# A change to a kernel

A Trainium2 kernel in Tile for eight cores. Each change is traced through the code before it is run; then its result is given, and at the end why.

## The inputs

From the reference program:

~~~python
kernel_name = 'mk_cond_seq_d2_seqx_r4_7568c9'
~~~

The reference program's inputs, by name, type and shape, before any split over the cores:

~~~text
x: bfloat16 [128, 64, 256]
cond_1024: bfloat16 [128, 256]
L0_cond_mat_qkv_w: bfloat16 [768, 256]
L0_cond_q_bias: bfloat16 [256]
L0_cond_v_bias: bfloat16 [256]
L0_cond_scale_mul: bfloat16 [1, 16, 1, 1]
L0_cond_proj_w: bfloat16 [256, 256]
L0_cond_proj_b: bfloat16 [256]
L0_cond_ada_w: bfloat16 [1536, 256]
L0_cond_ada_b: bfloat16 [1536]
L0_cond_fc1_w: bfloat16 [1024, 256]
L0_cond_fc1_b: bfloat16 [1024]
L0_cond_fc2_w: bfloat16 [256, 1024]
L0_cond_fc2_b: bfloat16 [256]
L1_cond_norm_g: bfloat16 [256]
L1_cond_norm_b: bfloat16 [256]
L1_cond_Wq: bfloat16 [256, 256]
L1_cond_bq: bfloat16 [256]
L1_cond_Wk: bfloat16 [256, 256]
L1_cond_bk: bfloat16 [256]
L1_cond_Wv: bfloat16 [256, 256]
L1_cond_bv: bfloat16 [256]
L1_cond_emb_W: bfloat16 [256, 512]
L1_cond_emb_b: bfloat16 [512]
L1_cond_sn_g: bfloat16 [256]
L1_cond_sn_b: bfloat16 [256]
L1_cond_out_W: bfloat16 [256, 256]
L1_cond_out_b: bfloat16 [256]
~~~

## The kernel

This version passes the check below.

~~~python
import math
from contextlib import ExitStack, nullcontext
import concourse.bass as bass
import concourse.tile as tile
from concourse import mybir
from concourse.libnrt import PhysicalAddress, get_dma_mask_from_physical, logical_to_physical_core_id
BF = mybir.dt.bfloat16
F32 = mybir.dt.float32
AF = mybir.ActivationFunctionType
OP = mybir.AluOpType
AX = mybir.AxisListType
ET = mybir.EngineType
NT = 8
ORDER = (
    "88180285218215053121312535230180258411132547182151833152154835232242353455273511"
    "21536224517411243163343182846351425135444141344641283422322131231342341317514212"
    "18125834124153332421314242233222124452321138412333433422555524435213512432446214"
    "24214424513532423232213422144233423141231146136412312234144216334331344312321241"
    "3441124214141534132433443143343123244444333244434"
)
NCH = 4
TPC = 2
CT = 256
def input_shard_spec():
    ax = ("core_a", "core_b", "hbm")
    return {"x": (ax, None, None), "cond_1024": (ax, None)}
def kernel(tc, ins, outs):
    nc = tc.nc
    out = outs[0]
    V, S, G, PE = nc.vector, nc.scalar, nc.gpsimd, nc.tensor
    groups = [list(range(8))]
    with ExitStack() as es:
        cst = es.enter_context(tc.tile_pool(name="cst", bufs=1))
        wk = es.enter_context(tc.tile_pool(name="wk", bufs=1))
        ps_a = es.enter_context(tc.tile_pool(name="ps_a", bufs=7, space=bass.MemoryType.PSUM))
        ps_b = es.enter_context(tc.tile_pool(name="ps_b", bufs=1, space=bass.MemoryType.PSUM))
        dr = es.enter_context(tc.tile_pool(name="dr", bufs=1, space=bass.MemoryType.DRAM))
        def C(shape, dt, name):
            return cst.tile(shape, dt, name=name)
        def W(shape, dt, name, tag=None, bufs=None):
            return wk.tile(shape, dt, name=name, tag=tag or name, **({"bufs": bufs} if bufs else {}))
        def PA(shape, dt, name):
            return ps_a.tile(shape, dt, name=name, tag="A")
        def PB(shape, dt, name):
            return ps_b.tile(shape, dt, name=name, tag="B")
        S.preload_act_table_set("natural_log_exp_and_others")
        startup = tc.manual_schedule(engines={ET.PE, ET.DVE, ET.Activation, ET.Pool, ET.SP})
        startup.__enter__()
        ident = C([128, 128], BF, "ident")
        G.memset(ident[:], 0.0)
        G.affine_select(out=ident[:], in_=ident[:], compare_op=OP.not_equal, fill=1.0, base=0,
                        pattern=[[-1, 128]], channel_multiplier=1)
        nhalf = C([128, NT], F32, "nhalf")
        G.memset(nhalf[:], -0.5)
        ones = C([128, 256], BF, "ones")
        V.memset(ones[:], 0.0)
        V.memset(ones[0:1, :], 1.0)
        x_sb = C([128, NT, 256], BF, "x_sb")
        xv = ins["x"][:, :, :].rearrange("s l c -> (s l) c").rearrange("(t p) c -> p t c", p=128)
        cond_sb = C([16, 256], BF, "cond_sb")
        adaT = cst.tile([128, 2, 1536], BF, name="adaT", tag="adaT")
        qkvT = C([128, 2, 768], BF, "qkvT")
        projT = C([128, 2, 256], BF, "projT")
        fc1T = C([128, 2, 1024], BF, "fc1T")
        fc2T = C([128, 8, 256], BF, "fc2T")
        ada_w = ins["L0_cond_ada_w"]
        def row(name, n, eng):
            t = C([1, n], BF, "r_" + name)
            eng.dma_start(out=t[:], in_=ins[name][:].unsqueeze(0))
            return t
        nc.scalar.dma_start(out=cond_sb[:], in_=ins["cond_1024"][:, :])
        nc.sync.dma_start(out=x_sb[:, 0:2], in_=xv[:, 0:2])
        nc.sync.dma_start_transpose(out=adaT[:, :, 512:1280], in_=ada_w[512:1280, :])
        nc.sync.dma_start_transpose(out=qkvT[:], in_=ins["L0_cond_mat_qkv_w"][:, :])
        adab = row("L0_cond_ada_b", 1536, nc.scalar)
        qb = row("L0_cond_q_bias", 256, nc.scalar)
        smr = C([1, 16], BF, "smr")
        nc.scalar.dma_start(out=smr[:], in_=ins["L0_cond_scale_mul"][:, :, :, :].rearrange("a h b c -> a (h b c)"))
        nc.sync.dma_start(out=x_sb[:, 2:8], in_=xv[:, 2:8])
        nc.sync.dma_start_transpose(out=adaT[:, :, 0:512], in_=ada_w[0:512, :])
        vbias = row("L0_cond_v_bias", 256, nc.scalar)
        projb = row("L0_cond_proj_b", 256, nc.scalar)
        nc.sync.dma_start_transpose(out=projT[:], in_=ins["L0_cond_proj_w"][:, :])
        nc.sync.dma_start_transpose(out=adaT[:, :, 1280:1536], in_=ada_w[1280:1536, :])
        fc1b = C([1, 1024], BF, "fc1b")
        W1 = C([128, 2, 768], BF, "W1")
        vb_col = C([4, 256], BF, "vb_col")
        bq = C([1, 256], BF, "bq")
        bv = C([1, 256], BF, "bv")
        embW = C([128, 2, 512], BF, "embW")
        embb = C([1, 512], BF, "embb")
        outW = C([128, 2, 256], BF, "outW")
        Gt = C([128, NT, 256], BF, "Gt")
        wz = C([128, 512], BF, "wz")
        V.memset(wz[:], 0.0)
        brow = C([128, 5, 256], BF, "brow")
        V.memset(brow[:], 0.0)
        gblk = C([128, 8], BF, "gblk")
        V.tensor_reduce(out=gblk[:], in_=ident[:].rearrange("p (a b) -> p a b", b=16), axis=AX.X, op=OP.max)
        onehot = C([128, 4, 64], BF, "onehot")
        V.tensor_copy(onehot[:], ident[:, :4].unsqueeze(2).to_broadcast([128, 4, 64]))
        gsum = C([128, 32], BF, "gsum")
        G.memset(gsum[:], 0.0)
        G.tensor_copy(gsum[:, 0:8], gblk[:])
        e16 = C([1, 128], BF, "e16")
        G.memset(e16[:], 0.0)
        selg = C([128, 4, 8], BF, "selg")
        G.tensor_copy(selg[:], ident[:].rearrange("p (j a) -> p j a", a=32)[:, :, 0:8])
        expd = C([128, 4, 128], BF, "expd")
        G.tensor_copy(expd[:].rearrange("p j (a b) -> p j a b", b=16),
                      selg[:].unsqueeze(3).to_broadcast([128, 4, 8, 16]))
        def layer_norm(src, eps, act=False):
            c = 0
            st = W([128, TPC, 6], F32, "st", tag=f"st{c}")
            mv = W([128, TPC, 2], F32, "mv", tag=f"mv{c}")
            for t in range(TPC):
                V.bn_stats(st[:, t], src[:, t])
            for t in range(TPC):
                V.bn_aggr(mv[:, t], st[:, t])
            rs = W([128, TPC], F32, "rs", tag=f"rs{c}")
            ve = W([128, TPC], F32, "ve", tag=f"ve{c}")
            V.tensor_scalar(ve[:], mv[:, :, 1], eps, None, OP.add)
            G.tensor_tensor(rs[:], ve[:], nhalf[:, :TPC], OP.pow)
            xh = W([128, TPC, 256], BF, "xh", tag=f"xh{c}")
            if act:
                nb = W([128, TPC], F32, "nb", tag=f"nb{c}")
                V.scalar_tensor_tensor(nb[:], mv[:, :, 0], -1.0, rs[:], OP.mult, OP.mult)
                for t in range(TPC):
                    S.activation(xh[:, t], src[:, t], AF.Identity, scale=rs[:, t:t + 1], bias=nb[:, t:t + 1])
                return xh
            for t in range(TPC):
                V.tensor_scalar(xh[:, t], src[:, t], mv[:, t, 0:1], rs[:, t:t + 1], OP.subtract, OP.mult)
            return xh
        w = PB([128, 512], F32, "warm")
        for _ in range(8):
            PE.matmul(w[:], lhsT=ident[:], rhs=wz[:], start=True, stop=True)
        ctp = PA([128, 2, 16], BF, "ctp")
        for k in range(2):
            PE.transpose(ctp[:, k], cond_sb[:, 128 * k:128 * k + 128], ident[:16, :16])
        ex = C([128, 32], F32, "ex")
        S.activation(ex[:], ctp[:].rearrange("p a b -> p (a b)"), AF.Exp, scale=-1.0)
        xh0 = layer_norm(x_sb[:, 0:2], 1e-6)
        V.tensor_scalar(ex[:], ex[:], 1.0, None, OP.add)
        V.reciprocal(ex[:], ex[:])
        scT = C([128, 2, 16], BF, "scT")
        V.tensor_tensor(scT[:].rearrange("p a b -> p (a b)"), ex[:], ctp[:].rearrange("p a b -> p (a b)"), OP.mult)
        smp = PB([128, 1], F32, "smp")
        for j in range(2):
            G.tensor_copy(e16[:, 32 * j:32 * j + 8], smr[:, 8 * j:8 * j + 8])
        PE.matmul(smp[:], lhsT=e16[:], rhs=ones[0:1, 0:1], start=True, stop=True)
        lsc = C([128, 1], F32, "lsc")
        V.tensor_scalar(lsc[:], smp[:], float(math.log(100.0)), 10.0 * math.log(2.0), OP.min, OP.add)
        def ada_matmuls(i):
            adp = PB([128, 4, 16], F32, "adp")
            for blk in range(4):
                col = (512, 1024)[blk // 2] + 256 * i + 128 * (blk % 2)
                for k in range(2):
                    PE.matmul(adp[:, blk], lhsT=adaT[:, k, col:col + 128], rhs=scT[:, k], start=(k == 0), stop=False)
                PE.matmul(adp[:, blk], lhsT=adab[:, col:col + 128], rhs=ones[0:1, :16], start=False, stop=True)
            return adp
        def ada_copies(i, adp):
            sc = C([128, 2, 16], BF, f"sc{i}")
            V.tensor_scalar(sc[:], adp[:, 0:2], 1.0, None, OP.add)
            sh = C([128, 2, 16], BF, f"sh{i}")
            V.tensor_copy(sh[:], adp[:, 2:4])
            return sc, sh
        def dense(*specs):
            ts = [cst.tile([128, 2, 16, 64], BF, name=name, tag=tag) for _, name, tag in specs]
            for t, (_, name, _) in zip(ts, specs):
                P_[name] = t[:].rearrange("p k s l -> p k (s l)")
            def fill(c):
                for t, (src, _, _) in zip(ts, specs):
                    G.tensor_copy(t[:, :, 4 * c:4 * c + 4], src[:, :, 4 * c:4 * c + 4].unsqueeze(3).to_broadcast([128, 2, 4, 64]))
            return fill
        sc1, sh1 = ada_copies(0, ada_matmuls(0))
        P_ = {"sc1": sc1, "sh1": sh1}
        def columns(rowt, n, name, dt=F32):
            p = PB([128, n], F32, "colp")
            for k in range(n):
                PE.matmul(p[:, k:k + 1], lhsT=rowt[:, 128 * k:128 * k + 128], rhs=ones[0:1, 0:1], start=True, stop=True)
            t = C([128, n], dt, name)
            V.tensor_copy(t[:], p[:])
            return t
        qbc = columns(qb, 2, "qbc")
        fill1 = dense((sc1[:], "S1", "D0"), (sh1[:], "H1", "D2"))
        def run(gens):
            for g in gens:
                next(g)
            for i in ORDER:
                next(gens["0123456789".index(i)], None)
        def ln(c, src, eps, act=False):
            yield
            st = W([128, TPC, 6], F32, "st", tag=f"st{c}")
            mv = W([128, TPC, 2], F32, "mv", tag=f"mv{c}")
            for t in range(TPC):
                V.bn_stats(st[:, t], src[:, t])
            for t in range(TPC):
                V.bn_aggr(mv[:, t], st[:, t])
            rs = W([128, TPC], F32, "rs", tag=f"rs{c}")
            ve = W([128, TPC], F32, "ve", tag=f"ve{c}")
            V.tensor_scalar(ve[:], mv[:, :, 1], eps, None, OP.add)
            yield
            G.tensor_tensor(rs[:], ve[:], nhalf[:, :TPC], OP.pow)
            xh = W([128, TPC, 256], BF, "xh", tag=f"xh{c}")
            if act:
                yield
                nb = W([128, TPC], F32, "nb", tag=f"nb{c}")
                V.scalar_tensor_tensor(nb[:], mv[:, :, 0], -1.0, rs[:], OP.mult, OP.mult)
                yield
                for t in range(TPC):
                    S.activation(xh[:, t], src[:, t], AF.Identity, scale=rs[:, t:t + 1], bias=nb[:, t:t + 1])
            else:
                yield
                for t in range(TPC):
                    V.tensor_scalar(xh[:, t], src[:, t], mv[:, t, 0:1], rs[:, t:t + 1], OP.subtract, OP.mult)
            return xh
        def transposed(xh):
            tp = PA([128, 2, 256], BF, "tp")
            for t in range(TPC):
                for k in range(2):
                    PE.transpose(tp[:, k, 128 * t:128 * t + 128], xh[:, t, 128 * k:128 * k + 128], ident[:])
            return tp
        def tok(c):
            return slice(CT * c, CT * c + CT)
        x1 = C([128, NT, 256], BF, "x1")
        x2 = C([128, NT, 256], BF, "x2")
        y_out = x1
        state = {}
        Vas = []
        for i in range(NCH):
            va = C([128, TPC, 16, 17], BF, f"va{i}")
            G.memset(va[:, :, :, 16:17], 1.0)
            Vas.append(va)
        def fills(fill):
            for c in range(NCH):
                yield
                fill(c)
        def attn(c, safe):
            cs = slice(2 * c, 2 * c + 2)
            if c == 0 and not safe:
                xh = xh0
            else:
                xh = yield from ln(c, x_sb[:, cs], 1e-6)
            yield
            tp = transposed(xh)
            yield
            xm = W([128, 2, CT], BF, "xm", tag=f"xm{c}")
            V.tensor_tensor(xm[:], tp[:], P_["S1"][:, :, tok(c)], OP.mult)
            V.tensor_tensor(xm[:], xm[:], P_["H1"][:, :, tok(c)], OP.add)
            rs2 = W([128, 2, 2, 2, CT], BF, "rs2", tag=f"A{c}")
            raw, sq = rs2[:, 0], rs2[:, 1]
            for i in range(2):
                yield
                p = PA([128, 2, CT], F32, "qkp")
                for m in range(2):
                    col = 256 * i + 128 * m
                    for k in range(2):
                        PE.matmul(p[:, m], lhsT=qkvT[:, k, col:col + 128], rhs=xm[:, k], start=(k == 0), stop=(k == 1))
                if i == 0:
                    yield
                    for m in range(2):
                        S.activation(raw[:, i, m], p[:, m], AF.Identity, bias=qbc[:, m:m + 1])
                        S.activation(sq[:, i, m], p[:, m], AF.Square, bias=qbc[:, m:m + 1])
                else:
                    yield
                    S.activation(sq[:, i], p[:], AF.Square)
                    S.activation(raw[:, i], p[:], AF.Copy)
            yield
            ssp = PA([128, CT], F32, "ssp")
            for j in range(4):
                PE.matmul(ssp[32 * j:32 * j + 32], lhsT=gsum[:], rhs=sq[:, j // 2, j % 2], start=True, stop=True, tile_position=(0, 32 * j))
            yield
            ssm = W([128, CT], F32, "ssm", tag=f"ssm{c}")
            V.tensor_scalar(ssm[:], ssp[:], 1e-24, None, OP.max)
            yield
            S.activation(ssm[:], ssm[:], AF.Ln, scale=float(2 ** 20))
            rT = W([128, CT], BF, "rT", tag=f"rT{c}")
            S.activation(rT[:], ssm[:], AF.Exp, scale=-0.5, bias=lsc[:])
            yield
            vp = PA([128, TPC, 256], F32, "vp")
            for t in range(TPC):
                for k in range(2):
                    PE.matmul(vp[:, t], lhsT=xm[:, k, 128 * t:128 * t + 128], rhs=qkvT[:, k, 512:768], start=(k == 0), stop=(k == 1))
            yield
            va = Vas[c]
            S.activation(va[:, :, :, 0:16], vp[:].rearrange("p t (h d) -> p t h d", d=16), AF.Copy)
            no2 = W([128, 2, 2, 2, CT], BF, "no2", tag=f"B{c}")
            nrm, odd = no2[:, 0], no2[:, 1]
            for i in range(2):
                yield
                rp = PA([128, 2, CT], F32, "rp")
                for m in range(2):
                    PE.matmul(rp[:, m], lhsT=expd[:, 2 * i + m], rhs=rT[:], start=True, stop=True)
                yield
                V.tensor_tensor(nrm[:, i], raw[:, i], rp[:], OP.mult)
            yield
            nc.sync.dma_start(out=odd[0:112], in_=nrm[16:128])
            srcs = (nrm, odd)
            nm4 = None
            if safe:
                mxr = W([128, TPC, 4, 32], BF, "mxr", bufs=1)
                V.memset(mxr[:], 0.0)
                mx = W([128, 4, TPC, 4], BF, "mx", bufs=1)
                spq = [PA([128, 512], F32, "spq") for _ in range(4)]
                for par in range(2):
                    for m in range(2):
                        for t in range(TPC):
                            for s in range(2):
                                for g in range(4):
                                    o = (t * 4 + m * 2 + par) * 64
                                    a, b = 32 * g, 32 * g + 16
                                    tk = slice(128 * t + 64 * s, 128 * t + 64 * s + 64)
                                    PE.matmul(spq[g][64 * s:64 * s + 64, o:o + 64], lhsT=srcs[par][a:b, 0, m, tk],
                                              rhs=srcs[par][a:b, 1, m, tk], start=True, stop=True, tile_position=(a, 64 * s))
                for g in range(4):
                    V.tensor_reduce(out=mx[:, g], in_=spq[g][:].rearrange("p (t j k) -> p t j k", t=2, k=64),
                                    axis=AX.X, op=OP.max)
                for rg in range(4):
                    for t in range(TPC):
                        V.tensor_copy(mxr[:, t, rg, 0:16].rearrange("p (g j) -> p g j", j=4), mx[:, :, t])
                mtp = PA([128, CT], BF, "mtp")
                for t in range(TPC):
                    PE.transpose(mtp[:, 128 * t:128 * t + 128], mxr[:, t].rearrange("p a b -> p (a b)"), ident[:])
                nm4 = W([128, CT], BF, "nm4", bufs=1)
                V.tensor_scalar(nm4[:], mtp[:], -1.0, None, OP.mult)
            yield
            P = W([128, 4, TPC, 4, 64], BF, "P", tag=f"A{c}")
            sp = [PA([128, 512], F32, "sp") for _ in range(4)]
            for par in range(2):
                for m in range(2):
                    for t in range(TPC):
                        for s in range(2):
                            for g in range(4):
                                j = m * 2 + par
                                o = (t * 4 + j) * 64
                                a, b = 32 * g, 32 * g + 16
                                tk = slice(128 * t + 64 * s, 128 * t + 64 * s + 64)
                                PE.matmul(sp[g][64 * s:64 * s + 64, o:o + 64], lhsT=srcs[par][a:b, 1, m, tk], rhs=srcs[par][a:b, 0, m, tk],
                                          start=True, stop=not safe, tile_position=(a, 64 * s))
                                if safe:
                                    PE.matmul(sp[g][64 * s:64 * s + 64, o:o + 64], lhsT=P_["sel"][a:b, 4 * g + j], rhs=nm4[a:b, tk],
                                              start=False, stop=True, tile_position=(a, 64 * s))
            yield
            for g in range(4):
                S.activation(P[:, g].rearrange("p t j q -> p (t j q)"), sp[g][:], AF.Exp)
            rec = W([128, TPC, 16], F32, "rec", tag=f"rec{c}")
            on = W([128, TPC, 16, 16], BF, "on", tag=f"on{c}")
            for t in range(TPC):
                yield
                o_ = PA([128, 16, 17], F32, "op")
                for hd in range(16):
                    m, g, par = hd // 8, (hd % 8) // 2, hd % 2
                    for s in range(2):
                        PE.matmul(o_[64 * s:64 * s + 64, hd], lhsT=P[64 * s:64 * s + 64, g, t, m * 2 + par], rhs=va[64 * s:64 * s + 64, t, hd],
                                  start=True, stop=True, tile_position=(64 * s, 64 * s))
                yield
                V.reciprocal(rec[:, t], o_[:, :, 16])
                V.tensor_tensor(on[:, t], o_[:, :, 0:16], rec[:, t].unsqueeze(2).to_broadcast([128, 16, 16]), OP.mult)
            yield
            tp2 = transposed(on[:].rearrange("p t h d -> p t (h d)"))
            yield
            oT = W([128, 2, CT], BF, "oT", tag=f"oT{c}")
            S.activation(oT[:], tp2[:], AF.Copy)
            yield
            pp = PA([128, TPC, 256], F32, "pp")
            for t in range(TPC):
                for k in range(2):
                    PE.matmul(pp[:, t], lhsT=oT[:, k, 128 * t:128 * t + 128], rhs=projT[:, k], start=(k == 0), stop=False)
                PE.matmul(pp[:, t], lhsT=ones[:, :128], rhs=brow[:, 0], start=False, stop=True)
            yield
            tt = W([128, TPC, 256], BF, "tt", tag=f"tt{c}")
            V.tensor_tensor(tt[:], pp[:], P_["Gam"][:, cs, 0:256], OP.mult)
            V.tensor_tensor(x1[:, cs], tt[:], x_sb[:, cs], OP.add)
        def ffn(c, safe):
            cs = slice(2 * c, 2 * c + 2)
            xh = yield from ln(c, x1[:, cs], 1e-6)
            yield
            tp = transposed(xh)
            yield
            xm = W([128, 2, CT], BF, "xm", tag=f"xm{c}")
            V.tensor_tensor(xm[:], tp[:], P_["S2"][:, :, tok(c)], OP.mult)
            V.tensor_tensor(xm[:], xm[:], P_["H2"][:, :, tok(c)], OP.add)
            hT = W([128, 8, CT], BF, "hT", tag=f"B{c}")
            for q in range(4):
                yield
                hp = PA([128, 2, CT], F32, "hp")
                for fi in range(2):
                    f = 2 * q + fi
                    for k in range(2):
                        PE.matmul(hp[:, fi], lhsT=fc1T[:, k, 128 * f:128 * f + 128], rhs=xm[:, k], start=(k == 0), stop=(k == 1))
                yield
                for fi in range(2):
                    f = 2 * q + fi
                    S.activation(hT[:, f], hp[:, fi], AF.Gelu, bias=P_["f1c"][:, f:f + 1])
            yield
            fp = PA([128, TPC, 256], F32, "fp")
            for t in range(TPC):
                for f in range(8):
                    PE.matmul(fp[:, t], lhsT=hT[:, f, 128 * t:128 * t + 128], rhs=fc2T[:, f], start=(f == 0), stop=False)
                PE.matmul(fp[:, t], lhsT=ones[:, :128], rhs=brow[:, 1], start=False, stop=True)
            yield
            tt = W([128, TPC, 256], BF, "tt", tag=f"tt{c}")
            V.tensor_tensor(tt[:], fp[:], P_["Gam"][:, cs, 256:512], OP.mult)
            V.tensor_tensor(x2[:, cs], tt[:], x1[:, cs], OP.add)
        def params():
            yield
            gmp = PB([16, 512], F32, "gmp")
            for k in range(2):
                PE.matmul(gmp[:], lhsT=scT[:, k], rhs=adaT[:, k, 0:512], start=(k == 0), stop=False)
            PE.matmul(gmp[:], lhsT=ones[0:1, :16], rhs=adab[:, 0:512], start=False, stop=True)
            yield
            gms = C([16, 512], BF, "gms")
            S.activation(gms[:], gmp[:], AF.Copy)
            yield
            gmd = dr.tile([16, 512], BF, name="gmd")
            nc.sync.dma_start(out=gmd[:], in_=gms[:])
            yield
            Gam = C([128, NT, 512], BF, "Gam")
            gv = gmd[:].rearrange("(t two) c -> two t c", two=2)
            for i in range(2):
                nc.sync.dma_start(out=Gam[64 * i:64 * i + 64], in_=gv[i:i + 1].broadcast_to([64, NT, 512]))
            P_["Gam"] = Gam
            vbc = yield from cols(vbias, 2, "vbc", BF)
            yield
            pbp = PB([1, 256], F32, "pbp")
            for k in range(2):
                PE.matmul(pbp[:], lhsT=vbc[:, k:k + 1], rhs=projT[:, k], start=(k == 0), stop=False)
            PE.matmul(pbp[:], lhsT=ones[0:1, 0:1], rhs=projb[:], start=False, stop=True)
            yield
            V.tensor_copy(brow[0:1, 0], pbp[:])
            yield
            adp = ada_matmuls(1)
            yield
            sc2, sh2 = ada_copies(1, adp)
            P_.update(sc2=sc2, sh2=sh2, fill2=dense((sc2[:], "S2", "D1"), (sh2[:], "H2", "D3")))
            P_["f1c"] = yield from cols(fc1b, 8, "f1c", F32)
            yield
            vcp = PB([128, 2, 4], BF, "vcp")
            for k in range(2):
                PE.transpose(vcp[:, k], vb_col[:, 128 * k:128 * k + 128], ident[:4, :4])
            yield
            vc = C([128, 2, 4], F32, "vc")
            V.tensor_copy(vc[:], vcp[:])
            nb_bf = C([128, 2], BF, "nb_bf")
            V.tensor_copy(nb_bf[:], vcp[:, :, 1])
            W1g = C([128, 2, 768], BF, "W1g")
            for k in range(2):
                yield
                V.tensor_scalar(W1g[:, k], W1[:, k], vc[:, k, 0:1], None, OP.mult)
            hsum = C([128, 2, 16], F32, "hsum")
            wqv = W1g[:, :, 0:256].rearrange("p k (h d) -> p k h d", d=16)
            yield
            V.tensor_reduce(out=hsum[:], in_=wqv, axis=AX.X, op=OP.add)
            V.tensor_scalar(hsum[:], hsum[:], 1.0 / 16, None, OP.mult)
            for k in range(2):
                yield
                V.tensor_tensor(wqv[:, k], wqv[:, k], hsum[:, k].unsqueeze(2).to_broadcast([128, 16, 16]), OP.subtract)
            qbf = C([1, 256], F32, "qbf")
            for i, (col, br) in enumerate(((0, bq), (512, bv))):
                yield
                p = PB([1, 256], F32, "qvp")
                for k in range(2):
                    PE.matmul(p[:], lhsT=nb_bf[:, k:k + 1], rhs=W1[:, k, col:col + 256], start=(k == 0), stop=False)
                PE.matmul(p[:], lhsT=ones[0:1, 0:1], rhs=br[:], start=False, stop=True)
                if i == 0:
                    yield
                    bsum = C([1, 16], F32, "bsum")
                    pv = p[:].rearrange("p (h d) -> p h d", d=16)
                    V.tensor_reduce(out=bsum[:], in_=pv, axis=AX.X, op=OP.add)
                    V.tensor_scalar(bsum[:], bsum[:], 1.0 / 16, None, OP.mult)
                    V.tensor_tensor(qbf[:].rearrange("p (h d) -> p h d", d=16), pv, bsum[:].unsqueeze(2).to_broadcast([1, 16, 16]), OP.subtract)
                    yield
                    G.tensor_copy(brow[0:1, 2], qbf[:])
                else:
                    yield
                    V.tensor_copy(brow[0:1, 3], p[:])
            yield
            emp = PB([128, 4, 16], F32, "emp")
            for blk in range(4):
                for k in range(2):
                    PE.matmul(emp[:, blk], lhsT=embW[:, k, 128 * blk:128 * blk + 128], rhs=scT[:, k], start=(k == 0), stop=False)
                PE.matmul(emp[:, blk], lhsT=embb[:, 128 * blk:128 * blk + 128], rhs=ones[0:1, :16], start=False, stop=True)
            yield
            em1 = C([128, 2, 16], F32, "em1")
            V.tensor_scalar(em1[:], emp[:, 0:2], 1.0, None, OP.add)
            Ac = C([128, 2, 16], BF, "Ac")
            Bc = C([128, 2, 16], BF, "Bc")
            for k in range(2):
                V.tensor_scalar(Ac[:, k], em1[:, k], vc[:, k, 2:3], None, OP.mult)
                V.scalar_tensor_tensor(Bc[:, k], em1[:, k], vc[:, k, 3:4], emp[:, 2 + k], OP.mult, OP.add)
            qc0 = yield from cols(brow[0:1, 2], 2, "qc0", F32)
            yield
            qshift = C([128, 2], F32, "qshift")
            G.tensor_scalar(qshift[:], qc0[:], -40.0, None, OP.add)
            outWh = C([128, 2, 256], BF, "outWh")
            G.tensor_scalar(outWh[:], outW[:], 0.5, None, OP.mult)
            P_.update(W1g=W1g, outWh=outWh, qshift=qshift, qc0=qc0, Ac=Ac, Bc=Bc)
            wsq = C([128, 2, 256], BF, "wsq")
            yield
            G.tensor_tensor(wsq[:], W1g[:, :, 0:256], W1g[:, :, 0:256], OP.mult)
            G.tensor_tensor(qbf[:], qbf[:], qbf[:], OP.mult)
            yield
            n2p = PB([1, 256], F32, "n2p")
            for k in range(2):
                PE.matmul(n2p[:], lhsT=onec[:], rhs=wsq[:, k], start=(k == 0), stop=(k == 1))
            yield
            bad = C([1, 256], F32, "bad")
            V.tensor_scalar(bad[:], n2p[:], (110.0 / 16.0) ** 2, None, OP.is_gt)
            V.scalar_tensor_tensor(bad[:], qbf[:], 100.0, bad[:], OP.is_gt, OP.max)
            V.scalar_tensor_tensor(bad[:, 0:16], smr[:], math.log(80.0), bad[:, 0:16], OP.is_gt, OP.max)
            badr = C([1, 1], F32, "badr")
            V.tensor_reduce(out=badr[:], in_=bad[:], axis=AX.X, op=OP.max)
            flag = C([1, 1], mybir.dt.int32, "flag")
            V.tensor_copy(flag[:], badr[:])
            P_["flag"] = flag
            yield
            open_collective()
        def cols(rowt, n, name, dt):
            yield
            p = PB([128, n], F32, "colp")
            for k in range(n):
                PE.matmul(p[:, k:k + 1], lhsT=rowt[:, 128 * k:128 * k + 128], rhs=ones[0:1, 0:1], start=True, stop=True)
            yield
            t = C([128, n], dt, name)
            V.tensor_copy(t[:], p[:])
            return t
        def loads():
            yield
            nc.sync.dma_start(out=fc1b[:], in_=ins["L0_cond_fc1_b"][:].unsqueeze(0))
            yield
            nc.sync.dma_start(out=brow[0:1, 1], in_=ins["L0_cond_fc2_b"][:].unsqueeze(0))
            nc.sync.dma_start(out=brow[0:1, 4], in_=ins["L1_cond_out_b"][:].unsqueeze(0))
            for i, n in enumerate(("L1_cond_Wq", "L1_cond_Wk", "L1_cond_Wv")):
                yield
                nc.sync.dma_start(out=W1[:, :, 256 * i:256 * i + 256], in_=ins[n][:, :].rearrange("(k p) o -> p k o", p=128))
            for i, n in enumerate(("L1_cond_norm_g", "L1_cond_norm_b", "L1_cond_sn_g", "L1_cond_sn_b")):
                yield
                nc.sync.dma_start(out=vb_col[i:i + 1, :], in_=ins[n][:].unsqueeze(0))
            yield
            nc.sync.dma_start_transpose(out=fc1T[:], in_=ins["L0_cond_fc1_w"][:, :])
            yield
            nc.sync.dma_start_transpose(out=fc2T[:], in_=ins["L0_cond_fc2_w"][:, :])
            yield
            nc.sync.dma_start(out=bq[:], in_=ins["L1_cond_bq"][:].unsqueeze(0))
            nc.sync.dma_start(out=bv[:], in_=ins["L1_cond_bv"][:].unsqueeze(0))
            yield
            nc.sync.dma_start(out=embb[:], in_=ins["L1_cond_emb_b"][:].unsqueeze(0))
            nc.sync.dma_start(out=embW[:], in_=ins["L1_cond_emb_W"][:, :].rearrange("(k p) o -> p k o", p=128))
            yield
            nc.sync.dma_start(out=outW[:], in_=ins["L1_cond_out_W"][:, :].rearrange("(k p) o -> p k o", p=128))
            cv = ins["cond_1024"][:, :].rearrange("(t two) c -> two t c", two=2)
            for i in range(2):
                yield
                nc.sync.dma_start(out=Gt[64 * i:64 * i + 64], in_=cv[i:i + 1].broadcast_to([64, NT, 256]))
        def fills2():
            yield
            P_["fill2"](0)
            for c in range(1, NCH):
                yield
                P_["fill2"](c)
            for c in range(NCH):
                yield
                if c == 0:
                    P_["fill3"] = dense((P_["Ac"][:], "Ad", "D0"), (P_["Bc"][:], "Bd", "D2"))
                P_["fill3"](c)
        noh = C([128, 4, 64], BF, "noh")
        G.tensor_scalar(noh[:], onehot[:, 0:4], -1.0, None, OP.mult)
        nohv = noh[:].rearrange("p a b -> p (a b)")
        g2 = C([128, 2], BF, "g2")
        V.tensor_reduce(out=g2[:], in_=gblk[:].rearrange("p (g a) -> p a g", a=2), axis=AX.X, op=OP.max)
        onec = C([128, 1], BF, "onec")
        G.memset(onec[:], 1.0)
        mkrs, v1s, ctxs = [], [], []
        def constants():
            for i in range(NCH):
                yield
                t = C([128, 256], BF, f"mkr{i}")
                G.memset(t[:], 0.0)
                mkrs.append(t)
                t = C([128, 2, 4, 34], BF, f"ctx{i}")
                G.tensor_copy(t[:, :, :, 32:34].rearrange("p s j a -> p (s j) a"), g2[:].unsqueeze(1).to_broadcast([128, 8, 2]))
                ctxs.append(t)
                t = C([128, TPC, 8, 33], BF, f"v1_{i}")
                G.memset(t[:, :, :, 32:33], 1.0)
                v1s.append(t)
        def open_collective():
            land = C([128, 7, NT, 256], BF, "land")
            land2 = dr.tile([128, 7, NT, 256], BF, name="land2")
            cc = es.enter_context(tc.collective(replica_groups=groups, shared_outs=[land[:], land2[:]], sems=NCH + 1))
            P_.update(land=land, land2=land2, cc=cc)
        def layer1(c, safe):
            cs = slice(2 * c, 2 * c + 2)
            xh = yield from ln(c, x2[:, cs], 1e-5, True)
            yield
            tp = transposed(xh)
            yield
            xn = W([128, 2, CT], BF, "xn", tag=f"xm{c}")
            S.activation(xn[:], tp[:], AF.Copy)
            W1g, outWh, qshift = (P_[k] for k in ("W1g", "outWh", "qshift"))
            yield
            ktp = PA([128, 2, CT], F32, "ktp")
            for m in range(2):
                for k in range(2):
                    PE.matmul(ktp[:, m], lhsT=W1g[:, k, 256 + 128 * m:384 + 128 * m], rhs=xn[:, k], start=(k == 0), stop=(k == 1))
            yield
            mk = W([128, 2, 4], BF, "mk", tag=f"mk{c}")
            V.tensor_reduce(out=mk[:], in_=ktp[:].rearrange("p m (s l) -> p m s l", l=64), axis=AX.X, op=OP.max)
            yield
            mkp = PA([4, 256], BF, "mkp")
            for m in range(2):
                PE.transpose(mkp[:, 128 * m:128 * m + 128], mk[:, m], ident[:])
            yield
            mkr = mkrs[c]
            V.tensor_copy(mkr[0:4], mkp[:])
            yield
            kp = PA([128, TPC, 256], F32, "kp")
            for t in range(TPC):
                for k in range(2):
                    PE.matmul(kp[:, t], lhsT=xn[:, k, 128 * t:128 * t + 128], rhs=W1g[:, k, 256:512], start=(k == 0), stop=False)
                PE.matmul(kp[:, t], lhsT=nohv[:, 128 * t:128 * t + 128], rhs=mkr[:], start=False, stop=True)
            yield
            Ek = W([128, TPC, 256], BF, "Ek", tag=f"A{c}")
            S.activation(Ek[:], kp[:], AF.Exp)
            yield
            vp = PA([128, TPC, 256], F32, "v1p")
            for t in range(TPC):
                for k in range(2):
                    PE.matmul(vp[:, t], lhsT=xn[:, k, 128 * t:128 * t + 128], rhs=W1g[:, k, 512:768], start=(k == 0), stop=False)
                PE.matmul(vp[:, t], lhsT=ones[:, :128], rhs=brow[:, 3], start=False, stop=True)
            yield
            v1 = v1s[c]
            S.activation(v1[:, :, :, 0:32], vp[:].rearrange("p t (g d) -> p t g d", d=32), AF.Copy)
            nmq = None
            if safe:
                qn = PA([128, TPC, 256], F32, "qn")
                for t in range(TPC):
                    for k in range(2):
                        PE.matmul(qn[:, t], lhsT=xn[:, k, 128 * t:128 * t + 128], rhs=W1g[:, k, 0:256], start=(k == 0), stop=False)
                    PE.matmul(qn[:, t], lhsT=ones[:, :128], rhs=brow[:, 2], start=False, stop=True)
                mq = W([128, TPC, 16], BF, "mq", bufs=1)
                V.tensor_reduce(out=mq[:], in_=qn[:].rearrange("p t (h d) -> p t h d", d=16), axis=AX.X, op=OP.max)
                mqp = PA([16, CT], BF, "mqp")
                for t in range(TPC):
                    PE.transpose(mqp[:, 128 * t:128 * t + 128], mq[:, t], ident[:])
                nmq = W([16, CT], BF, "nmq", bufs=1)
                V.tensor_scalar(nmq[:], mqp[:], -1.0, None, OP.mult)
            yield
            qp = PA([128, 2, CT], F32, "q1p")
            for m in range(2):
                for k in range(2):
                    PE.matmul(qp[:, m], lhsT=W1g[:, k, 128 * m:128 * m + 128], rhs=xn[:, k], start=(k == 0), stop=(k == 1 and not safe))
                if safe:
                    PE.matmul(qp[:, m], lhsT=P_["exph"][:, m], rhs=nmq[:], start=False, stop=True)
            yield
            lt = W([128, 4, 2, CT], BF, "lt", tag=f"B{c}")
            Eq, hm, th, u = (lt[:, i] for i in range(4))
            for m in range(2):
                S.activation(Eq[:, m], qp[:, m], AF.Exp, bias=(P_["qc0"] if safe else qshift)[:, m:m + 1])
            yield
            cp = [PA([128, 4, 64], F32, "cp") for _ in range(2)]
            for t in range(TPC):
                for m in range(2):
                    for s in range(2):
                        for g in range(4):
                            PE.matmul(cp[s][32 * g:32 * g + 32, 2 * t + m, 0:33],
                                      lhsT=Ek[64 * s:64 * s + 64, t, 128 * m + 32 * g:128 * m + 32 * g + 32],
                                      rhs=v1[64 * s:64 * s + 64, t, 4 * m + g], start=True, stop=True, tile_position=(64 * s, 32 * g))
            yield
            rd = W([128, 2, 4], F32, "rd", tag=f"rd{c}")
            mr = W([128, 8, 2], BF, "mr", tag=f"mr{c}")
            for s in range(2):
                V.reciprocal(rd[:, s], cp[s][:, :, 32])
            V.tensor_tensor(mr[:], g2[:].unsqueeze(1).to_broadcast([128, 8, 2]),
                            rd[:].rearrange("p s j -> p (s j)").unsqueeze(2).to_broadcast([128, 8, 2]), OP.mult)
            ctx = ctxs[c]
            for s in range(2):
                V.tensor_tensor(ctx[:, s, :, 0:32].rearrange("p j (a l) -> p j a l", l=16),
                                cp[s][:, :, 0:32].rearrange("p j (a l) -> p j a l", l=16),
                                mr[:, 4 * s:4 * s + 4].unsqueeze(3).to_broadcast([128, 4, 2, 16]), OP.mult)
            yield
            yn = W([128, TPC, 2, 4, 32], BF, "yn", tag=f"on{c}")
            rq = W([128, 4, 4, 2], F32, "rq", tag=f"rq{c}")
            yp = [PA([128, 4, 64], F32, "yp") for _ in range(4)]
            for t in range(TPC):
                for m in range(2):
                    for s in range(2):
                        for g in range(4):
                            PE.matmul(yp[g][64 * s:64 * s + 64, 2 * t + m, 0:34],
                                      lhsT=Eq[32 * g:32 * g + 32, m, 128 * t + 64 * s:128 * t + 64 * s + 64],
                                      rhs=ctx[32 * g:32 * g + 32, s, 2 * t + m], start=True, stop=True, tile_position=(32 * g, 64 * s))
            yield
            for g in range(4):
                V.reciprocal(rq[:, g], yp[g][:, :, 32:34])
                V.tensor_tensor(yn[:, :, :, g].rearrange("p t m (a l) -> p (t m) a l", l=16),
                                yp[g][:, :, 0:32].rearrange("p j (a l) -> p j a l", l=16),
                                rq[:, g].unsqueeze(3).to_broadcast([128, 4, 2, 16]), OP.mult)
            yh = yield from ln(c, yn[:].rearrange("p t m g l -> p t (m g l)"), 1e-5, True)
            yield
            tp3 = transposed(yh)
            yield
            V.tensor_tensor(hm[:], tp3[:], P_["Ad"][:, :, tok(c)], OP.mult)
            yield
            V.tensor_tensor(hm[:], hm[:], P_["Bd"][:, :, tok(c)], OP.add)
            yield
            S.activation(th[:], hm[:], AF.Tanh, scale=0.5)
            yield
            V.tensor_tensor(u[:], hm[:], th[:], OP.mult)
            yield
            fp = PA([128, TPC, 256], F32, "fop")
            for t in range(TPC):
                ts_ = slice(128 * t, 128 * t + 128)
                for k in range(2):
                    PE.matmul(fp[:, t], lhsT=hm[:, k, ts_], rhs=outWh[:, k], start=(k == 0), stop=False)
                for k in range(2):
                    PE.matmul(fp[:, t], lhsT=u[:, k, ts_], rhs=outWh[:, k], start=False, stop=False)
                PE.matmul(fp[:, t], lhsT=ones[:, :128], rhs=brow[:, 4], start=False, stop=True)
            yield
            tt = W([128, TPC, 256], BF, "tt", tag=f"tt{c}")
            V.tensor_tensor(tt[:], fp[:], Gt[:, cs], OP.mult)
            V.tensor_tensor(y_out[:, cs], tt[:], x2[:, cs], OP.add)
        entered = []
        def ship(cs, dst_tile, sem):
            cc = P_["cc"]
            for arm in tc.SwitchCoreId([ET.Pool], n=128):
                r = arm.logical % 8
                if r == 0:
                    if not entered:
                        cc.wait_entry_barrier(synchronizes=[])
                    continue
                dst = logical_to_physical_core_id(arm.logical - r, arm.node_id_4)
                pa = PhysicalAddress.from_phys(dst, node_id=arm.node_id_4)
                cc.remote_dma(dst_tile[:, r - 1, cs], y_out[:, cs], remote_sem=sem, pid=pa.pnc, routing_id=pa.rid,
                              dma_engine_mask=get_dma_mask_from_physical(arm.pa.phys, dst))
            entered.append(1)
        ov = out[:, :, :].rearrange("s l c -> (s l) c").rearrange("(r t p) c -> p r t c", r=8, p=128)
        def store(cs, src_tile, sem):
            cc = P_["cc"]
            for arm in tc.SwitchCoreId([ET.Pool, ET.SP], n=128):
                if arm.logical % 8 == 0:
                    nsend = sum(bin(get_dma_mask_from_physical(logical_to_physical_core_id(arm.logical + r, arm.node_id_4), arm.pa.phys)).count("1") for r in range(1, 8))
                    cc.wait_inc(sem, nsend, acquire=[src_tile[:, :, cs]])
                    nc.sync.dma_start(out=ov[:, 0, cs], in_=y_out[:, cs])
                    for r in range(7):
                        nc.sync.dma_start(out=ov[:, r + 1, cs], in_=src_tile[:, r, cs])
        def cslice(c):
            return slice(2 * c, 2 * c + 2)
        def chunk(c):
            yield from attn(c, False)
            yield from ffn(c, False)
            yield from layer1(c, False)
            yield
            ship(cslice(c), P_["land"], P_["cc"].sems[c])
            if c:
                yield
                store(cslice(c - 1), P_["land"], P_["cc"].sems[c - 1])
        run([fills(fill1), chunk(0), chunk(1), chunk(2), chunk(3), params(), fills2(), constants(), loads()])
        startup.__exit__(None, None, None)
        land, land2, cc, flag = (P_[k] for k in ("land", "land2", "cc", "flag"))
        store(cslice(NCH - 1), land, cc.sems[NCH - 1])
        unsafe = nc.values_load(flag[0:1, 0:1], min_val=0, max_val=1)
        with tc.If(unsafe != 0):
            sel = cst.tile([128, 16, 64], BF, name="sel", tag="adaT")
            selr = C([128, 32], F32, "selr")
            V.tensor_reduce(out=selr[:], in_=ident[:].rearrange("p (g r) -> p r g", r=32), axis=AX.X, op=OP.max)
            V.tensor_copy(sel[:], selr[:, 0:16].unsqueeze(2).to_broadcast([128, 16, 64]))
            P_["sel"] = sel
            eh = C([16, 2, 128], BF, "eh")
            V.tensor_copy(eh[:].rearrange("p m (a b) -> p m a b", b=16),
                          ident[0:16, 0:16].rearrange("p (m a) -> p m a", a=8).unsqueeze(3).to_broadcast([16, 2, 8, 16]))
            P_["exph"] = eh
            fills = [dense((sc1[:], "S1", "D0"), (sh1[:], "H1", "D2")),
                     dense((P_["sc2"][:], "S2", "D1"), (P_["sh2"][:], "H2", "D3"))]
            for fill in fills:
                for c in range(NCH):
                    fill(c)
            for step in (attn, ffn):
                for c in range(NCH):
                    for _ in step(c, True):
                        pass
            fill = dense((P_["Ac"][:], "Ad", "D0"), (P_["Bc"][:], "Bd", "D2"))
            for c in range(NCH):
                fill(c)
                for _ in layer1(c, True):
                    pass
            ship(slice(0, NT), land2, cc.sems[NCH])
            store(slice(0, NT), land2, cc.sems[NCH])
~~~

## The check

Each version is built for the chip and then run in the instruction-level simulator with its race detector on. The run must end, and the outputs must be finite and agree with the reference within bounds. A version can fail by a data race, a semaphore race, a deadlock, NaN or inf, wrong values, a read of memory that it has not written, or a refusal by the build. The simulator fills memory that was never written with NaN and refuses most reads of bytes that still belong to an earlier tile. Tile gives a tile its slot at its first write; tiles of one tag take their slots in the order in which the code first writes them, while other ready work may be reordered; a deadlock over slots is found when the kernel is built.

## Change 1, to the kernel above

~~~diff
--- before.py
+++ after.py
@@ -95,6 +95,9 @@
         V.memset(wz[:], 0.0)
         brow = C([128, 5, 256], BF, "brow")
         V.memset(brow[:], 0.0)
+        swap = C([128, 128], BF, "swap")
+        for i in range(2):
+            V.tensor_copy(swap[:, 64 * i:64 * i + 64], ident[:, 64 - 64 * i:128 - 64 * i])
         gblk = C([128, 8], BF, "gblk")
         V.tensor_reduce(out=gblk[:], in_=ident[:].rearrange("p (a b) -> p a b", b=16), axis=AX.X, op=OP.max)
         onehot = C([128, 4, 64], BF, "onehot")
@@ -348,16 +351,21 @@
             for t in range(TPC):
                 yield
                 o_ = PA([128, 16, 17], F32, "op")
-                for hd in range(16):
+                for hd in (8 * m + j for j in range(8) for m in range(2)):
                     m, g, par = hd // 8, (hd % 8) // 2, hd % 2
                     for s in range(2):
-                        PE.matmul(o_[64 * s:64 * s + 64, hd], lhsT=P[64 * s:64 * s + 64, g, t, m * 2 + par], rhs=va[64 * s:64 * s + 64, t, hd],
-                                  start=True, stop=True, tile_position=(64 * s, 64 * s))
+                        d = 64 * (s ^ m)
+                        PE.matmul(o_[d:d + 64, hd], lhsT=P[64 * s:64 * s + 64, g, t, m * 2 + par], rhs=va[64 * s:64 * s + 64, t, hd],
+                                  start=True, stop=True, tile_position=(64 * s, d))
                 yield
                 V.reciprocal(rec[:, t], o_[:, :, 16])
                 V.tensor_tensor(on[:, t], o_[:, :, 0:16], rec[:, t].unsqueeze(2).to_broadcast([128, 16, 16]), OP.mult)
             yield
-            tp2 = transposed(on[:].rearrange("p t h d -> p t (h d)"))
+            tp2 = PA([128, 2, 256], F32, "tp2")
+            for t in range(TPC):
+                for k in range(2):
+                    PE.matmul(tp2[:, k, 128 * t:128 * t + 128], lhsT=on[:, t, 8 * k:8 * k + 8].rearrange("p h d -> p (h d)"),
+                              rhs=(ident, swap)[k][:], start=True, stop=True)
             yield
             oT = W([128, 2, CT], BF, "oT", tag=f"oT{c}")
             S.activation(oT[:], tp2[:], AF.Copy)
~~~

### Trace

1. Hunks, in order.
   - Hunk 1 adds an SBUF constant `swap`, [128, 128] BF, 256 bytes per partition, in pool `cst` (own tag). Two `V.tensor_copy` calls write it from column halves of `ident`.
   - Hunk 2a alters the order of `hd` in the probability-by-value loop of `attn`.
   - Hunk 2b alters the output partitions and `tile_position` of those matmuls: `d = 64 * (s ^ m)`. They write PSUM tile `o_` (pool `ps_a`, tag "A").
   - Hunk 2c replaces `transposed(on...)` by four matmuls into `tp2`, now F32, same pool and tag, with `ident` or `swap` as the moving operand.

   No semaphore, DMA or collective line changes.

2. `swap`, by hand. At i=0, `swap[:, 0:64]` takes `ident[:, 64:128]`. At i=1, `swap[:, 64:128]` takes `ident[:, 0:64]`. All 128 columns and 128 partitions are written, so no NaN remains. `ident` is written earlier by `G.memset` and `G.affine_select` and is a Tile tile, so the Pool-to-Vector dependency is tracked. Both operands are bf16 in SBUF, start at partition 0, and are legal for Vector. The result is swap[p, j] = 1 where p = (j + 64) mod 128. The growth of 256 bytes is small.

3. Loop order. The generator `(8 * m + j for j in range(8) for m in range(2))` yields 0, 8, 1, 9, 2, 10, ..., 7, 15. Each of the 16 heads occurs once. The generator's `m` is local to it, and the body then sets `m = hd // 8`, so `d` uses the right m. For hd=0: m=0, g=0, par=0. For hd=9: m=1, g=0, par=1. For hd=15: m=1, g=3, par=1. Both operand reads keep their indices.

4. Do the new outputs cover `o_`? For m=0, s=0 gives d=0 and s=1 gives d=64. For m=1, s=0 gives d=64 and s=1 gives d=0. Each column block `hd` of 17 is therefore filled on all 128 partitions. Vector's `reciprocal` of `o_[:, :, 16]` and the multiply read only written bytes, and numerator and denominator of a head share a partition. Coverage is complete.

5. Accumulation bits. Every one of these matmuls has `start=True, stop=True`, a single-matmul group. A start clears bits, not data, over the bank and the written quadrants, and no later matmul adds to these columns. No partial sum is lost.

6. Is the half exchange undone? For heads 8 to 15, partitions 0..63 of `on` hold s=1 and 64..127 hold s=0. The k=1 matmul gives out[c, j] = sum over p of on[p, c] * swap[p, j] = on[(j + 64) mod 128, c]. Column j=0 reads partition 64, the first query of s=0; j=127 reads partition 63, the last of s=1. For k=0, `ident` leaves the order alone. The slice `on[:, t, 8 * k:8 * k + 8]` covers features 128k..128k+127, as `transposed` did. The numbers come out right if each matmul lands.

7. `tp2` size and operands. [128, 2, 256] F32 is 2 * 256 * 4 = 2048 bytes, exactly one bank, and tag "A" already holds full banks such as `sp`. Each matmul has K=128, M=128, N=128 with bf16 operands and fp32 output, all in the full array, so one row tile only. It is read by ScalarE with `AF.Copy` into bf16 `oT`. Slot count per chunk is unchanged: one `PA` replaces the one inside `transposed`. This hunk raises no objection.

8. Are the new tile positions legal? `tile_position=(64 * s, d)`: the row equals the start partition of `P[64 * s:...]` and `va[64 * s:...]`, the column equals the start of `o_[d:d + 64]`. That is the match required of a tile position, with all values at 0 or 64. The build has no visible reason to refuse.

9. Which row tiles write which quadrants of the bank? `o_` is [128, 16, 17] F32, 16 * 17 * 4 = 1088 bytes, in a single bank. Before the change the position was (64s, 64s): row tile 0 wrote only partitions 0..63 and row tile 64 only 64..127, so the quadrants were disjoint. Now the first trips are:
   - hd=0, s=0: (0, 0), partitions 0..63, columns 0..16.
   - hd=0, s=1: (64, 64), partitions 64..127, columns 0..16.
   - hd=8, s=0: (0, 64), partitions 64..127, columns 136..152.
   - hd=8, s=1: (64, 0), partitions 0..63, columns 136..152.
   - hd=1, s=0: (0, 0), partitions 0..63, columns 17..33.

   So row tile 64 writes quadrants 2 and 3, and the very next instruction, from row tile 0, writes quadrants 2 and 3 of the same bank. The middle trip, hd=4 then 12, repeats it, and so does the last, hd=7 then 15.

10. Does anything keep those two writes apart? The columns are disjoint, so there is no overlap of bytes, but a PSUM bank is a single RAM per partition. The Trainium skill's PSUM page says that different column tiles may write one bank together on disjoint partitions, while different row tiles may not, and that software must synchronise them; two row tiles of one tiling mode in one bank and quadrant raise a collision. Here the output has 17 columns, above the 4 at which the error was seen.

11. Could issue order on TensorE close it? The skill's TensorE page describes matmuls in different row groups running concurrently, with starts about 4 ns apart and completions in program order. Completion in order does not stop the streams from overlapping: 17 columns last longer than that offset. The pair (64, 64) then (0, 64) uses different row groups, so overlap is what the array does. Tile gives two TensorE instructions only queue order, which is not sufficient across row tiles. No wait, other engine or `yield` lies between the two: the loop body is matmuls only.

12. Comparison with the neighbours. `sp[g]` uses row tile 32g with one bank per g, `cp[s]` row tile 64s with one bank per s, and `yp[g]` row tile 32g with one bank per g. Each of those separates row tiles by bank. The changed `o_` is the sole PSUM tile where two row tiles share bank and quadrants.

13. Remaining places. The same code serves `attn(c, True)`, so the conditional pass repeats the pattern. Vector's reads of `o_` follow all its writes by a tracked dependency.

14. Weighing. The arithmetic, coverage, space and operand rules hold, and the exchange is undone by `swap`. The fault is the unordered pair of writes from row tiles 64 and 0 into the same bank and quadrants, met in the first chunk's first `o_` and repeated for every t and chunk. A deadlock or refusal has no support in the printed lines. The forecast is that the race check reports a PSUM bank conflict; the residual doubt is whether the detector models two TensorE writes with disjoint columns.

Verdict before the run: it fails with a data race (chance of passing: 9 in 100).

### Result

The version failed with a data race.

~~~text
concourse.bass_interp.WorkerRaceCondition: Worker process crashed during simulation: 1 (exit code 1), 2 (exit code 1), 3 (exit code 1), 4 (exit code 1), 5 (exit code 1), 6 (exit code 1), 7 (exit code 1), 8 (exit code 1)
Worker 1 raised bass_rust.PsumBankConflict: PSUM bank conflict (core 0): PE WRITE(op_618) and the earlier PE WRITE(op_618) both use PSUM bank 5, partitions 64-95, and nothing orders them: the earlier instruction is PE instruction #394 and engine PE is only synchronized with PE instructions through #364. PSUM collision: two Tensor Engine matmuls from different row tiles (stationary operands at SBUF partitions 64 and 0, tiling mode 64x64) write the same PSUM bank quadrant (partitions 64-127 and 64-127) without ordering. The PE array runs different row tiles of one tiling mode concurrently; on tr [cut]
Prior Instruction I-620 :  PE Matmult out=[dt.float32@op_618_set+17408:[[272, 64], [1, 17]]] in=[dt.bfloat16@va0_238_set+34816:[[544, 64], [1, 17]], dt.bfloat16@P_522_set+131072:[[2048, 64], [1, 64]]] start_tensor_calc=True stop_tensor_calc=True tile_size=(64, 64) tile_position=(64, 64) ldweights=False  layer=timed_kernel
Current Instruction I-621 :  PE Matmult out=[dt.float32@op_618_set+17544:[[272, 64], [1, 17]]] in=[dt.bfloat16@va0_238_set+136:[[544, 64], [1, 17]], dt.bfloat16@P_522_set+128:[[2048, 64], [1, 64]]] start_tensor_calc=True stop_tensor_calc=True tile_size=(64, 64) tile_position=(0, 64) ldweights=False  layer=timed_kernel
Prior Instruction Traceback:
File "kernel.py", line 764, in kernel
run([fills(fill1), chunk(0), chunk(1), chunk(2), chunk(3), params(), fills2(), constants(), loads()])
File "kernel.py", line 193, in run
next(gens["0123456789".index(i)], None)
File "kernel.py", line 756, in chunk
yield from attn(c, False)
~~~

## Trying a fix

Step 9 found it: I-620 (row tile 64) and I-621 (row tile 0) both write `op_618` in PSUM bank 5, partitions 64-127, unordered. A repair must give each row tile its own `o_`, so the outer loop should run over `s`, packing both `t`.

~~~diff
--- before.py
+++ after.py
@@ -349,16 +349,20 @@
             rec = W([128, TPC, 16], F32, "rec", tag=f"rec{c}")
             on = W([128, TPC, 16, 16], BF, "on", tag=f"on{c}")
-            for t in range(TPC):
-                yield
-                o_ = PA([128, 16, 17], F32, "op")
-                for hd in (8 * m + j for j in range(8) for m in range(2)):
-                    m, g, par = hd // 8, (hd % 8) // 2, hd % 2
-                    for s in range(2):
+            for s in range(2):
+                yield
+                o_ = PA([128, TPC, 8, 17], F32, "op")
+                for t in range(TPC):
+                    for hd in (8 * m + j for j in range(8) for m in range(2)):
+                        m, g, par = hd // 8, (hd % 8) // 2, hd % 2
                         d = 64 * (s ^ m)
-                        PE.matmul(o_[d:d + 64, hd], lhsT=P[64 * s:64 * s + 64, g, t, m * 2 + par], rhs=va[64 * s:64 * s + 64, t, hd],
+                        PE.matmul(o_[d:d + 64, t, hd % 8], lhsT=P[64 * s:64 * s + 64, g, t, m * 2 + par], rhs=va[64 * s:64 * s + 64, t, hd],
                                   start=True, stop=True, tile_position=(64 * s, d))
                 yield
-                V.reciprocal(rec[:, t], o_[:, :, 16])
-                V.tensor_tensor(on[:, t], o_[:, :, 0:16], rec[:, t].unsqueeze(2).to_broadcast([128, 16, 16]), OP.mult)
+                for m in range(2):
+                    d = 64 * (s ^ m)
+                    hs = slice(8 * m, 8 * m + 8)
+                    V.reciprocal(rec[d:d + 64, :, hs], o_[d:d + 64, :, :, 16])
+                    V.tensor_tensor(on[d:d + 64, :, hs], o_[d:d + 64, :, :, 0:16],
+                                    rec[d:d + 64, :, hs].unsqueeze(3).to_broadcast([64, TPC, 8, 16]), OP.mult)
             yield
             tp2 = PA([128, 2, 256], F32, "tp2")
~~~

Each `o_` now receives only row tile 64s, while its column tiles still alternate. Both `t` fit in 2 * 8 * 17 * 4 = 1088 bytes, one bank. Two `o_` tiles and four yields per `attn` remain, so slot pressure and `ORDER` are unchanged. The four (s, m) pairs cover all of `on` in the layout that `swap` expects. The new risk is the half-partition Vector slices and their broadcast; both start at 0 or 64 and use three free dimensions, as `yn` does. Chance of passing: 91 in 100.

The patched version passed the check.

The run reports no unordered pair on the paths it executed in the simulator; the patched version was not run on a chip. The patch cures the fault: each `o_` has one row tile. It gives up the alternation of row tiles between matmuls and takes eight Vector instructions per `attn` here, where four stood. "must give each row tile its own `o_`" is too strong: a shared bank also serves if each row tile keeps its own quadrants.

## Why change 1 failed

The rule, from the Trainium skill's PSUM page: different row tiles of one tiling mode may not write one bank and quadrant at the same time, disjoint columns included, and software has to order them. Before the change, `tile_position=(64 * s, 64 * s)` gave each row tile its own quadrants. The page measured error 1004 at four or more fp32 columns; here there are 17, so the same error is to be expected on a chip (this kernel was not run on one).

The trace in hindsight. The forecast was right for the right cause. Steps 9 to 11 decided it, and they hold.

Recounting gives the same figures: 1088 bytes for `o_`, 2048 for `tp2`, and the swap index (j + 64) mod 128.

The doubt left in step 14, whether the detector models two TensorE writes with disjoint columns, is settled: it does. The `swap` and `tp2` reasoning of steps 2, 6 and 7 is supported by the patched version, which keeps those lines and passes.

To carry over. When a change gives matmuls a new row/column `tile_position`, list for each PSUM bank which row tiles write each 32-partition quadrant. Two row tiles in one quadrant of a bank can collide even with disjoint columns, when only queue order lies between them.
